# A change to a kernel

A Trainium2 kernel in raw Bass. Each change is traced through the code before it is run; then its result is given, and at the end why.

## The inputs

From the reference program:

~~~python
kernel_name = 'mk_decoder_postln_d1_seqx_r8_0bb897'
~~~

The reference program's inputs, by name, type and shape:

~~~text
x: float32 [8, 256, 128]
ctx_1024: float32 [8, 1601, 128]
L0_attn_Wq: float32 [128, 128]
L0_attn_Wk: float32 [128, 128]
L0_attn_Wv: float32 [128, 128]
L0_attn_Wp: float32 [128, 128]
L0_attn_pos_emb_k: float32 [256, 8]
L0_xattn_Wq: float32 [128, 128]
L0_xattn_Wk: float32 [128, 128]
L0_xattn_Wv: float32 [128, 128]
L0_xattn_Wo: float32 [128, 128]
L0_ffn_Wr: float32 [128, 8]
L0_ffn_W1: float32 [8, 128, 512]
L0_ffn_W2: float32 [8, 512, 128]
~~~

## The kernel

This version passes the check below. Parts that the changes do not touch are left out, as marked.

~~~python
import concourse.bass as bass
from concourse import mybir
from contextlib import ExitStack
def decoder_layer(nc, x, ctx_in, w_self, pos_emb, w_cross, w_router, w1, w2, out):
    f32, bf16, i32 = mybir.dt.float32, mybir.dt.bfloat16, mybir.dt.int32
    ALU = mybir.AluOpType
    ACT = mybir.ActivationFunctionType
    AX = mybir.AxisListType.X
    P = 128
    B, S, D = x.shape
    TK = ctx_in.shape[1]
    HD = pos_emb.shape[1]
    H = D // HD
    R = pos_emb.shape[0] // 2
    E, _, FF = w1.shape
    ST = S // P
    TT = -(-TK // P)
    LAST0 = TK - P
    OVER = (TT - 1) * P - LAST0
    TP = -(-TK // 4) * 4
    CAP = int(1.25 * B * S / E)
    SCALE = float(HD) ** -0.5
    EPS = 1e-5
    G = 4
    HG = H // G
    NP = 3
    KR = NP * NP * HD
    KM = KR + NP
    V1 = HD + 1
    LAG = 6
    SLOTS = -(-TT // 2)
    BLK = SLOTS * H
    NCH = 4
    C0 = [TK * c // NCH for c in range(NCH + 1)]
# ... lines 35 to 37 left out
    NTOK = B * ST
# ... lines 39 to 42 left out
    for s in range(16):
        for k in range(SLOTS):
# ... lines 45 to 58 left out
            if 6 <= s <= 9 and k in (3, 6):
                use(s, k, ("kp", "vp")[(s - 6) // 2], 2 * ((s - 6) % 2) + (k == 6))
# ... lines 61 to 65 left out
    assert NU % 2 == 0
    index = {(n, a): u for u, (_, _, n, a) in enumerate(uses)}
    slot_uses = {}
    for s, k, n, a in uses:
        slot_uses.setdefault((s, k), []).append((n, a))
    ctx = ExitStack()
    with ctx:
        def sb(name, shape, dt=f32):
# ... lines 74 to 82 stand in the diff
        d_rel = nc.dram_tensor("d_rel", (G, ST, P, HG * RW), f32).ap()
        d_so = nc.dram_tensor("d_so", (B, H, V1, S), f32).ap()
        d_o = nc.dram_tensor("d_o", (B, H, V1, S), f32).ap()
        d_disp = nc.dram_tensor("d_disp", (E * CAP, D), f32).ap()
        d_eout = nc.dram_tensor("d_eout", (E * CAP, D), f32).ap()
        ident = sb("ident", [P, P])
        ones_bf = sb("ones_bf", [P, P], bf16)
        upper = sb("upper", [P, P], bf16)
        vmask = sb("vmask", [P, 1])
        minus_half = sb("minus_half", [P, NTOK])
        rank = sb("rank", [P, E])
# ... lines 94 to 97 left out
        etab = bias_raw[0:HD, 13 * D:17 * D]
        etmp = bias_raw[0:HD, 17 * D:21 * D]
        epart = bias_raw[0:HD, 21 * D:27 * D].bitcast(bf16).rearrange("p (c r) -> p c r", c=NP)
        wT = sb("wT", [P, 8, D])
        WQ, WK, WV, WP, XQ, XK, XV, XO = range(8)
        wr = sb("wr", [P, E])
        posr = sb("posr", [P, 2, HD])
        estack = sb("estack", [KR, 4 * P], bf16)
# ... lines 106 to 108 left out
        sq = sb("sq", [KR, H, S], bf16)
        sk = sb("sk", [KR, H, S], bf16)
        sv = sb("sv", [P, ST, H, V1])
# ... lines 112 to 127 left out
        ctxs = sb("ctxs", [P, TT, D])
        ctxT = sb("ctxT", [P, TK])
        k32 = sb("k32", [P, TP])
        tmp32 = sb("tmp32", [P, TP])
        kp = sb("kp", [P, NP, TP], bf16)
        qkp, qp = kp[:, :, 0:2 * S], kp[:, :, 0:S]
        vst = sb("vst", [P, G, TT, HG, V1])
        ks_raw = sb("ks_raw", [P, H * TP], bf16)
        ks = ks_raw[0:KM, :].rearrange("p (h t) -> p h t", h=H)
        qs = sb("qs", [KM, H, S], bf16)
        vb = sb("vb", [P, G, TT, HG, V1])
# ... lines 139 to 142 left out
        mp = sb("mp", [HG * ST, NP, P], bf16)
# ... lines 144 to 155 left out
        pe_ = sb("pe_", [P, ST, E])
        pmx = sb("pmx", [P, ST])
        psm = sb("psm", [P, ST])
        oh = sb("oh", [P, ST, E])
        okk = sb("okk", [P, ST])
        ohb = sb("ohb", [P, ST, E], bf16)
        acc = sb("acc", [P, 2, E], bf16)
        cum = sb("cum", [P, ST, E])
# ... lines 164 to 172 left out
        NR = -(-CAP // P)
        FT = FF // P
        ks32, over = ks_raw[:].bitcast(f32), [0]
        def later(*shape):
            n, at = 1, over[0]
            for d in shape:
                n *= d
            over[0] += n
            assert over[0] <= H * TP // 2
            names = "abc"[:len(shape)]
            return ks32[:, at:at + n].rearrange(f"p ({' '.join(names)}) -> p {' '.join(names)}",
                                                **dict(zip(names, shape)))
        w1s = later(2, FF)
        w2s = later(2, FT * D).rearrange("p i (f d) -> p i f d", f=FT)
        ein = later(2, NR, D)
        einT = later(2, CAP)
        hT = later(2, FT, CAP)
        eo = later(2, NR, D)
        comb = later(NTOK, D)
        st3 = sb("st3", [P, NTOK, 6])
        mv3 = sb("mv3", [P, NTOK, 2])
        rs3 = sb("rs3", [P, NTOK])
        banks = [ctx.enter_context(nc.psum_tensor(f"bank{i}", [P, 512], f32)) for i in range(8)]
        b_sc = banks[0:2]
        b_mx = banks[2:4]
# ... lines 198 to 209 stand in the diff
        s_zero = sem("dispatch_zeroed")
        s_x = sem("x_loaded")
        s_ctx = sem("ctx_loaded")
        s_full = [sem("side_bank0_written"), sem("side_bank1_written")]
        s_read = [sem("side_bank0_read"), sem("side_bank1_read")]
        s_sqp = sem("self_parts_steps")
        s_sqd = sem("self_parts_stored")
        s_sst = sem("self_stacks_loaded")
# ... lines 218 to 231 left out
        s_qp = sem("q_parts_steps")
        s_qd = sem("q_parts_stored")
        s_kp = sem("k_parts_steps")
        s_kd = sem("k_parts_stored")
        s_ql = [sem(f"q_stack_loaded_{g}") for g in range(G)]
        s_kl = [sem(f"k_stack_loaded_{g}") for g in range(G)]
# ... lines 238 to 260 left out
        s_disp = sem("dispatch_rows_ready")
        s_x2c = sem("x2_kept")
        s_sct = sem("tokens_dispatched")
        s_ew = [sem("expert_weights_loaded_0"), sem("expert_weights_loaded_1")]
        s_et = sem("expert_rows_transposed")
        s_etc = sem("expert_rows_kept")
        s_eh = sem("expert_hidden_written")
        s_ehs = sem("expert_hidden_kept_scalar")
# ... lines 269 to 275 stand in the diff
        s_res = sem("result_ready")
        s_out = sem("output_stored")
        s_passed = {e: sem(f"waits_passed_{n}") for e, n in (
            (mybir.EngineType.SP, "sp"), (mybir.EngineType.Pool, "pool"), (mybir.EngineType.DVE, "dve"))}
        def wait_alone(eng, s, v):
            eng.wait_ge(s, v).then_inc(s_passed[eng.engine], 1)
        def wait(eng, s, v):
            if isinstance(v, int):
                if v > 0:
                    eng.wait_ge(s, v)
            elif eng.engine in (mybir.EngineType.SP, mybir.EngineType.Pool):
                wait_alone(eng, s, v)
            else:
                eng.wait_ge(s, v)
        class Steps:
            def __init__(self, eng, s, per, alone=False):
                self.eng, self.s, self.per, self.k, self.alone = eng, s, per, 0, alone
            def link(self, b, ins):
                self.k = self.k % self.per + 1
                ins.then_inc(self.s, 1)
                if self.alone and not isinstance(b, int):
# ... lines 297 to 318 left out
        def run(eng, maxima, attend, finish, side, maxt):
            def period(b, prev=True, cur=True, nxt=True):
                for s in range(H):
                    for k in range(SLOTS):
# ... lines 323 to 336 left out
            for s in range(H):
                for k in range(SLOTS):
                    side(0, s, k)
            period(0, prev=False)
            with eng.Fori(1, B - 1) as b:
                period(b)
            period(B - 1, nxt=False)
            period(B, cur=False, nxt=False)
# ... lines 345 to 347 left out
        NPC = 4
# ... lines 349 to 351 left out
        def _(sp):
# ... lines 353 to 355 left out
            sp.dma_start(posr[:], pos_emb.rearrange("(r p) d -> p r d", p=P)).then_inc(s_win, 16)
            wait(sp, s_ep, NPC)
            sp.dma_start(d_e.rearrange("a d r -> d a r"), epart[:]).then_inc(s_ed, 16)
            wait(sp, s_ed, 16)
            for c in range(NP):
                sp.dma_start(estack[c * NP * HD:(c + 1) * NP * HD, :],
                             d_e.rearrange("a d r -> (a d) r")).then_inc(s_est, 16)
            wait(sp, s_const, NCONST)
# ... lines 364 to 387 stand in the diff
                    sp.dma_start(xin[:], x[bass.ds(b, 1)].rearrange("o (t p) d -> p (o t) d", p=P)
                                 ).then_inc(s_x, 16)
                    for n in (2, 3):
                        wait_full(sp, b - 1, "ctxT", n)
                    sp.dma_start(ctxs[:, 0:TT - 1, :], ctx_in[bass.ds(b, 1), 0:(TT - 1) * P, :]
# ... lines 393 to 409 stand in the diff
                            for n in (2, 3):
                                wait_read(sp, b, "qe", g * 8 + st * HG + n)
                            wait(sp, s_bias[g % 2][st], 16 * (2 * (b - 1) + g // 2 + 1))
                            sp.dma_start(d_rel[g, st], qe[:, st]).then_inc(s_rel[g % 2][st], 16)
                    if (s, k) == ((3, 1), (4, 1), (6, 1), (8, 1))[g]:
                        wait(sp, s_z, ST * (H * b + HG * (g - 1)))
                        for st in range(ST):
                            wait(sp, s_rel[g % 2][st], 16 * (2 * b + g // 2 + 1))
                            sp.dma_start(bias[:, g % 2, st],
                                         bass.AP(tensor=d_rel.tensor, offset=(g * ST + st) * P * HG * RW + P,
# ... lines 420 to 428 left out
                if k == SLOTS - 1:
# ... lines 430 to 436 left out
            def store(b, raw, scratch, p, done):
                sp.dma_start(scratch[bass.ds(b, 1), 2 * p:2 * p + 2].rearrange("o h e s -> e (o h) s"),
                             raw[:, p % 2]).then_inc(done[p % 2], 16)
            def spread(b, num, den, scratch, stored, done):
                for i in range(2):
                    wait(sp, stored[i], 16 * H // 4 * (b + 1))
                sp.dma_start(num[:], scratch[bass.ds(b, 1), :, 0:HD].rearrange("o h d s -> (o h) d s")
                             ).then_inc(done, 16)
                sp.dma_start(den[:], scratch[bass.ds(b, 1), :, HD].rearrange("o h s -> (o h) s").unsqueeze(1)
                             .to_broadcast([H, HD, S])).then_inc(done, 16)
# ... lines 447 to 450 left out
            def maxima(b, s, k):
                if (s, k) == (1, SLOTS - 1):
                    stacks(b, 2)
                if (s, k) == (5, SLOTS - 1):
                    stacks(b, 3)
                if k == 4 and s in (HG, 2 * HG, 3 * HG):
                    rows(b, s // HG - 1)
            def finish(b, s, k):
                if (s, k) == (0, 4):
                    rows(b, G - 1)
# ... lines 461 to 465 left out
            def rows(b, g):
                wait(sp, s_md, 16 * (G * b + g + 1))
                sp.dma_start(qs[KR:KM, g * HG:(g + 1) * HG, :].rearrange("r h s -> r (h s)"),
                             d_m[bass.ds(b, 1), :, g * HG:(g + 1) * HG]
                             .rearrange("o c h t s -> (o c) (h t s)")).then_inc(s_ml[g], 16)
            run(sp, maxima, attend, finish, side, nothing)
            wait(sp, s_pv, B * BLK)
# ... lines 473 to 479 stand in the diff
                                 ).then_inc(s_ew[i], 16)
                    wait(sp, s_sct, 16 * NTOK)
                    for r in range(NR):
# ... lines 483 to 493 stand in the diff
            for j in range(0, NTOK, 4):
                wait(sp, s_res, j // 4 + 1)
                sp.dma_start(out.rearrange("b (t p) d -> p (b t) d", p=P)[:, j:j + 4, :],
                             comb[:, j:j + 4, :]).then_inc(s_out, 16)
            wait(sp, s_out, 16 * NTOK // 4)
        @block.gpsimd
        def _(pool):
            nc.gpsimd.memset(ident[:], 0.0).then_inc(s_const, 1)
            nc.gpsimd.memset(upper[:], 1.0).then_inc(s_const, 1)
            nc.gpsimd.memset(vmask[:], 1.0).then_inc(s_const, 1)
            nc.gpsimd.memset(zeros[:], 0.0).then_inc(s_const, 1)
            nc.gpsimd.iota(rank[:], pattern=[[-1, E]], base=E, channel_multiplier=0,
# ... lines 506 to 511 left out
            nc.gpsimd.affine_select(out=vmask[:], in_=vmask[:], compare_op=ALU.is_ge, fill=0.0, base=-OVER,
                                    pattern=[[0, 1]], channel_multiplier=1).then_inc(s_const, 1)
            nc.gpsimd.memset(minus_half[:], -0.5)
            nc.gpsimd.memset(ones_bf[:], 1.0).then_inc(s_const, 1)
            def deviation(n, mv, rs, step, done):
                nc.gpsimd.tensor_scalar(rs, mv, EPS, None, ALU.add).then_inc(step, 1)
                wait(pool, step, n + 1)
                nc.gpsimd.tensor_tensor(rs, rs, minus_half[:, 0:rs.shape[1]], ALU.pow).then_inc(done, 1)
            def split(b, src, tmp, part, steps):
                steps.link(b, nc.gpsimd.tensor_copy(part(0), src))
                steps.link(b, nc.gpsimd.tensor_tensor(tmp, src, part(0), ALU.subtract))
# ... lines 523 to 551 stand in the diff
                if (s, k) == (13, 5):
# ... lines 553 to 562 stand in the diff
                wait(pool, s_m32, G * b + g + 1)
                wait(pool, s_md, 16 * (G * b + g))
                split(G * b + g, m32[:], mt[:], lambda a: mp[:, a, :], m_steps)
                pool.dma_start(d_m[bass.ds(b, 1), :, g * HG:(g + 1) * HG].rearrange("o c h t s -> (h t) (o c) s"),
                               mp[:]).then_inc(s_md, 16)
            def finish(b, s, k):
                if (s, k) == (7, 6):
                    wait(pool, s_mv2, b + 1)
                    deviation(b, mv2[:, :, 1], rs2[:], s_rch[1], s_rs2)
                if (s, k) == (10, 4):
                    wait(pool, s_disp, b + 1)
                    wait(pool, s_zero, 16 * (E * CAP // (5 * P)))
                    for st in range(ST):
                        nc.gpsimd.indirect_dma_start(
                            out=d_disp, out_offset=bass.IndirectOffsetOnAxis(ap=slot_i[:, st:st + 1], axis=0),
                            in_=x2[:, st, :], in_offset=None, bounds_check=E * CAP - 1,
                            oob_is_err=False).then_inc(s_sct, 16)
                    nc.gpsimd.tensor_copy(xall[:, bass.ds(b * ST, ST), :], x2[:])
                    nc.gpsimd.tensor_copy(slots[:, bass.ds(b * ST, ST)], slot_i[:])
                    nc.gpsimd.tensor_copy(fac[:, bass.ds(b * ST, ST)], fac1[:]).then_inc(s_x2c, 1)
                    wait(pool, s_sct, 16 * ST * (b + 1))
            run(pool, nothing, nothing, finish, side, maxt)
            wait(pool, s_x2c, B)
            wait(pool, s_pv, B * BLK)
# ... lines 587 to 593 stand in the diff
                    in_offset=bass.IndirectOffsetOnAxis(ap=slots[:, j:j + 1], axis=0),
                    bounds_check=E * CAP - 1, oob_is_err=False).then_inc(s_g, 16)
            wait(pool, s_g, 16 * NTOK)
            for n in range(NTOK // 4):
                wait(pool, s_mv3, n + 1)
                deviation(n, mv3[:, 4 * n:4 * n + 4, 1], rs3[:, 4 * n:4 * n + 4], s_rch[2], s_rs3)
        @block.scalar
        def _(act):
# ... lines 602 to 608 left out
            def side(b, s, k):
                for name, arg in slot_uses.get((s, k), ()):
                    if name == "xT":
                        keep(b, name, arg, xT[:], S)
                    if name == "qk":
                        wait(act, s_qp, NPC * b)
                        keep(b, name, arg, qk32[:], 2 * S)
                    if name == "ctxT":
# ... lines 617 to 619 left out
                        else:
                            nc.scalar.copy(ctxT[:, (TT - 1) * P:TK], bank[:, OVER:P]).then_inc(read, 1)
                    if name == "kp":
                        keep(b, name, arg, k32[:, C0[arg]:C0[arg + 1]], C0[arg + 1] - C0[arg])
# ... lines 624 to 628 left out
                    if name == "x1T":
                        keep(b, name, arg, x1T[:], S)
                    if name == "cq":
                        keep(b, name, arg, q32, S)
                if 4 <= s <= 11 and k in (3, 4):
                    h = 2 * (s - 4) + k - 3
                    act.wait_ge(s_nb, H * b + h + 1)
                    for st in range(ST):
# ... lines 637 to 642 stand in the diff
                wait(act, s_pv, n - 1)
# ... lines 644 to 651 stand in the diff
                    wait(act, s_od[h // 2 % 2], 16 * (H // 4 * b + h // 4))
                nc.scalar.copy(oraw[:, h // 2 % 2, h % 2, :],
                               b_o[h % 2 * 32:h % 2 * 32 + V1, 0:S]).then_inc(s_oc, 1)
            def maxt(b, g):
                act.wait_ge(s_mT, G * b + g + 1)
                wait(act, s_mp, NPC * (G * b + g))
                nc.scalar.copy(m32[:], b_fin[0:HG * ST, 0:P]).then_inc(s_m32, 1)
            def finish(b, s, k):
                if (s, k) == (6, 0):
                    keep_head(b, H - 1)
# ... lines 662 to 668 left out
            def experts(e2):
                for i in range(2):
                    e = e2 * 2 + i
                    act.wait_ge(s_et, e + 1)
                    nc.scalar.copy(einT[:, i, :], banks[0][:, 0:CAP]).then_inc(s_etc, 1)
                    for f in range(0, FT, 2):
                        act.wait_ge(s_eh, e * FT + f + 1)
                        nc.scalar.activation(hT[:, i, f, :], banks[1 + f][:, 0:CAP], ACT.Relu).then_inc(s_ehs, 1)
            experts(0)
            with act.Fori(1, E // 2) as e2:
                experts(e2)
        @block.vector
# ... lines 681 to 703 stand in the diff
                steps.link(b, last)
                for t in tiles:
                    last = nc.vector.bn_aggr(mv[:, t, :], stats[:, t, :])
                last.then_inc(done, 1)
            def normalize(y, mv, rs, dst, tiles):
                for t in tiles:
                    last = nc.vector.tensor_scalar(dst[:, t, :], y[:, t, :], mv[:, t, 0:1], rs[:, t:t + 1],
                                                   ALU.subtract, ALU.mult)
                return last
            def side(b, s, k):
                if (s, k) == (12, 5):
                    dve.wait_ge(s_son, 32 * (b + 1))
                    dch.link(b, nc.vector.reciprocal(soden[:], soden[:]))
                    nc.vector.tensor_tensor(soT[:], sonum[:], soden[:], ALU.mult).then_inc(s_so, 1)
                for name, arg in slot_uses.get((s, k), ()):
                    if name == "v":
                        bank, read = wait_full(dve, b, name, arg)
                        nc.vector.tensor_copy(sv[:, :, :, 0:HD],
                                              bank[:, 0:ST * D].rearrange("p (t h d) -> p t h d", t=ST, h=H)
                                              ).then_inc(read, 1)
                    if name == "vp":
                        wait(dve, s_vl[G - 1], 16 * b)
                        bank, read = wait_full(dve, b, name, arg)
                        for t in range(4 * arg, min(4 * arg + 4, TT)):
                            src = bank[:, (t % 4) * D:(t % 4 + 1) * D].rearrange("p (g h d) -> p g h d", g=G, h=HG)
                            if t < TT - 1:
                                last = nc.vector.tensor_copy(vst[:, :, t, :, 0:HD], src)
                            else:
                                last = nc.vector.tensor_scalar(vst[:, :, t, :, 0:HD], src, vmask[:, 0:1], None,
                                                               ALU.mult)
                        last.then_inc(read, 1)
                    if name == "sc":
# ... lines 736 to 748 left out
                        nc.vector.tensor_scalar(snb[:, h, :], smx[:, h, :], -SCALE, None, ALU.mult).then_inc(s_nb, 1)
# ... lines 750 to 769 left out
            def maxima(b, h, k):
                for i in ((k,) if k < SLOTS - 1 else (k, k + 1)):
# ... lines 772 to 775 left out
                if k == SLOTS - 1 and h % HG == HG - 1:
# ... lines 777 to 780 left out
            def finish(b, s, k):
                if (s, k) == (7, 1):
                    dve.wait_ge(s_on, 32 * (b + 1))
                    fch.link(b, nc.vector.reciprocal(oden[:], oden[:]))
                    nc.vector.tensor_tensor(oT[:], onum[:], oden[:], ALU.mult).then_inc(s_or, 1)
                if (s, k) == (7, 5):
                    dve.wait_ge(s_fw, NF * b + 1)
                    dve.wait_ge(s_x1c, b + 1)
                    nc.vector.tensor_tensor(y2[:], b_fin[:, 0:ST * D].rearrange("p (t d) -> p t d", t=ST),
                                            xall[:, bass.ds(b * ST, ST), :], ALU.add).then_inc(s_fr, 1)
# ... lines 791 to 795 left out
                if (s, k) == (9, 0):
                    dve.wait_ge(s_fw, NF * b + 3)
                    logits = b_fin[:, 0:ST * E].rearrange("p (t e) -> p t e", t=ST)
                    fch.link(b, nc.vector.tensor_reduce(lmx[:], logits, AX, ALU.max))
                    nc.vector.tensor_tensor(pe_[:], logits, lmx[:].unsqueeze(2).to_broadcast([P, ST, E]),
                                            ALU.subtract).then_inc(s_fr, 1)
                if (s, k) == (9, 3):
# ... lines 803 to 805 left out
                    fch.link(b, nc.vector.tensor_tensor(oh[:], pe_[:], pmx[:].unsqueeze(2).to_broadcast([P, ST, E]),
                                                        ALU.is_equal))
                    fch.link(b, nc.vector.tensor_tensor(oh[:], oh[:],
                                                        rank[:].unsqueeze(1).to_broadcast([P, ST, E]), ALU.mult))
                    nc.vector.reciprocal(psm[:], psm[:])
                    fch.link(b, nc.vector.tensor_reduce(okk[:], oh[:], AX, ALU.max))
                    nc.vector.tensor_tensor(fac1[:], pmx[:], psm[:], ALU.mult)
                    nc.vector.tensor_tensor(ohb[:], oh[:], okk[:].unsqueeze(2).to_broadcast([P, ST, E]),
                                            ALU.is_equal).then_inc(s_oh, 1)
                if (s, k) == (10, 2):
                    dve.wait_ge(s_fw, NF * b + 4)
                    nc.vector.tensor_tensor(cum[:], b_fin[:, 0:ST * E].rearrange("p (t e) -> p t e", t=ST), ohb[:],
                                            ALU.mult).then_inc(s_fr, 1)
                    dve.wait_ge(s_fr, NF * b + 4)
                    nc.vector.tensor_reduce(pos[:], cum[:], AX, ALU.add)
                    fch.link(b, nc.vector.tensor_tensor(acc[:, 0], acc[:, 0], ohb[:, 0, :], ALU.add))
                    nc.vector.tensor_scalar(kept[:], pos[:], float(CAP), None, ALU.is_le)
                    nc.vector.tensor_scalar(base[:], okk[:], -float(CAP), float(E * CAP - 1), ALU.mult, ALU.add)
                    fch.link(b, nc.vector.tensor_tensor(acc[:, 0], acc[:, 0], ohb[:, 1, :], ALU.add))
                    nc.vector.tensor_tensor(base[:], base[:], pos[:], ALU.add)
                    fch.link(b, nc.vector.tensor_scalar(koff[:], kept[:], -OOB, OOB, ALU.mult, ALU.add))
                    nc.vector.tensor_scalar(fac1[:], fac1[:], -1.0, None, ALU.add)
                    fch.link(b, nc.vector.tensor_tensor(slot_i[:], base[:], koff[:], ALU.add))
                    fch.link(b, nc.vector.tensor_tensor(fac1[:], fac1[:], kept[:], ALU.mult))
                    nc.vector.tensor_scalar(fac1[:], fac1[:], 1.0, None, ALU.add).then_inc(s_disp, 1)
            run(dve, maxima, nothing, finish, side, nothing)
            def experts(e2):
                for i in range(2):
                    e = e2 * 2 + i
                    for f in range(1, FT, 2):
# ... lines 836 to 841 stand in the diff
                                          banks[5 + i][:, 0:full * D].rearrange("p (t d) -> p t d", t=full)
                                          ).then_inc(s_eo, 1)
                    n = CAP - full * P
                    nc.vector.tensor_copy(eo[0:n, i, full, :], banks[5 + i][0:n, full * D:(full + 1) * D]
                                          ).then_inc(s_eo, 1)
            experts(0)
            with dve.Fori(1, E // 2) as e2:
                experts(e2)
            cch = Steps(dve, s_cch, 2)
            for n in range(NTOK // 4):
                tiles = range(4 * n, 4 * n + 4)
                dve.wait_ge(s_g, 16 * NTOK)
                for t in tiles:
                    last = nc.vector.scalar_tensor_tensor(comb[:, t, :], comb[:, t, :], fac[:, t:t + 1],
                                                          xall[:, t, :], ALU.mult, ALU.add)
# ... lines 857 to 862 left out
        def _(pe):
            pe.wait_ge(s_const, NCONST)
            pe.wait_ge(s_win, 16 * 10)
            for w in range(8):
                last = nc.tensor.transpose(banks[w // 4][:, (w % 4) * D:(w % 4 + 1) * D], wraw[:, w, :], ident[:])
                if w % 4 == 3:
                    last.then_inc(s_wt, 1)
            for r in range(2):
# ... lines 871 to 877 stand in the diff
                if name == "xT":
                    pe.wait_ge(s_x, 16 * (b + 1))
                if name == "ctxT" and arg == 0:
                    pe.wait_ge(s_ctx, 32 * (b + 1))
                if name == "qk":
                    wait_read(pe, b, "xT")
                if name == "kp" and arg == 0:
                    for n in (2, 3):
                        wait_read(pe, b, "ctxT", n)
                if name == "qe" and arg == 0:
                    pe.wait_ge(s_sst, 16 * (1 + NP) * (b + 1))
                    pe.wait_ge(s_est, 16 * NP)
# ... lines 890 to 912 left out
                if name == "ctxT":
                    for t in range(4 * arg, min(4 * arg + 4, TT)):
                        last = nc.tensor.transpose(bank[:, (t % 4) * P:(t % 4 + 1) * P], ctxs[:, t, :], ident[:])
                if name == "kp":
                    last = mm(bank[:, 0:C0[arg + 1] - C0[arg]], wT[:, XK, :], ctxT[:, C0[arg]:C0[arg + 1]])
                if name == "vp":
                    for t in range(4 * arg, min(4 * arg + 4, TT)):
                        t0 = t * P if t < TT - 1 else LAST0
                        last = mm(bank[:, (t % 4) * D:(t % 4 + 1) * D], ctxT[:, t0:t0 + P], wT[:, XV, :])
                if name == "qe":
                    g, st, n = arg // 8, arg % 8 // HG, arg % HG
                    e0 = (ST - 1 - st) * P
                    last = mm(bank[:, 0:RW], sq[:, g * HG + n, st * P:(st + 1) * P], estack[:, e0:e0 + RW])
                if name == "sc":
                    for st in range(ST):
                        last = mm(bank[:, st * S:(st + 1) * S], sq[:, arg, st * P:(st + 1) * P], sk[:, arg, :])
# ... lines 929 to 933 left out
                if name == "pv":
                    for n in range(2):
                        for jt in range(ST):
                            last = mm(bank[0:V1, n * S:(n + 1) * S], sv[:, jt, 2 * arg + n, :],
# ... lines 938 to 941 left out
                if name == "x1T":
                    for st in range(ST):
                        last = nc.tensor.transpose(bank[:, st * P:(st + 1) * P], x1[:, st, :], ident[:])
                if name == "cq":
                    last = mm(bank[:, 0:S], wT[:, XQ, :], x1T[:])
                last.then_inc(full, 1)
            def side(b, s, k):
# ... lines 949 to 958 stand in the diff
                    mm(b_mx[i % 2][:, 0:C0[c + 1] - C0[c]], qs[0:KR, h, st * P:(st + 1) * P],
                       ks[0:KR, h, C0[c]:C0[c + 1]]).then_inc(s_l1, 1)
            def maxt(b, g):
                pe.wait_ge(s_nm, G * b + g + 1)
                wait(pe, s_m32, G * b + g)
                if g in (1, 2):
                    wait(pe, s_fr, NF * (b - 1) + (1 if g == 1 else NF))
# ... lines 966 to 968 left out
            def scores(b, h, k):
                n = b * BLK + h * SLOTS + k
                i, g = h * SLOTS + k, h // HG
# ... lines 972 to 974 left out
                for t in range(2 * k, min(2 * k + 2, TT)):
                    t0 = t * P if t < TT - 1 else LAST0
                    last = mm(b_sc[i % 2][:, (t % 2) * S:(t % 2 + 1) * S], ks[:, h, t0:t0 + P], qs[:, h, :])
                last.then_inc(s_l2, 1)
            def attend(b, h, k):
                n = b * BLK + h * SLOTS + k
                i, g = h * SLOTS + k, h // HG
                if isinstance(b, int) and (b, h, k) == (0, 0, 0):
                    scores(b, h, k)
                if k < SLOTS - 1:
                    scores(b, h, k + 1)
                elif h < H - 1:
                    scores(b, h + 1, 0)
                elif not (isinstance(b, int) and b == B - 1):
# ... lines 989 to 994 left out
                for t in range(2 * k, min(2 * k + 2, TT)):
                    last = mm(b_o[h % 2 * 32:h % 2 * 32 + V1, 0:S], vb[:, g, t, h % HG, :],
                              pr[:, i % 2, (t % 2) * S:(t % 2 + 1) * S], start=t == 0, stop=t == TT - 1, shared=True)
                last.then_inc(s_pv, 1)
            def finish(b, s, k):
                def bank_free(j, maxima_done):
                    if j:
                        wait(pe, s_fr, NF * b + j)
                    if maxima_done is not None:
# ... lines 1004 to 1016 left out
                if (s, k) == (8, 6):
                    bank_free(2, None)
                    for st in range(ST):
                        last = mm(b_fin[:, st * E:(st + 1) * E], x2T[:, st * P:(st + 1) * P], wr[:])
                    last.then_inc(s_fw, 1)
                if (s, k) == (10, 1):
                    pe.wait_ge(s_oh, b + 1)
                    bank_free(3, None)
                    mm(b_fin[:, 0:E], upper[:], ohb[:, 0, :], stop=False)
                    mm(b_fin[:, 0:E], ones_bf[:], acc[:, 0], start=False)
                    mm(b_fin[:, E:2 * E], upper[:], ohb[:, 1, :], stop=False)
                    mm(b_fin[:, E:2 * E], ones_bf[:], ohb[:, 0, :], start=False, stop=False)
                    mm(b_fin[:, E:2 * E], ones_bf[:], acc[:, 0], start=False).then_inc(s_fw, 1)
            def last_maxt(b, n):
                if isinstance(b, int) and b == B - 1:
                    return G * B
                return G * (b + 1) + n
            run(pe, maxima, attend, finish, side, maxt)
            def experts(e2):
                for i in range(2):
                    e = e2 * 2 + i
                    pe.wait_ge(s_ew[i], 16 * (2 + NR) * (e2 + 1))
                    wait(pe, s_etc, e)
                    for r in range(NR):
                        n = min(P, CAP - r * P)
                        last = nc.tensor.transpose(banks[0][:, r * P:r * P + n], ein[0:n, i, r, :], ident[0:n, 0:n])
                    last.then_inc(s_et, 1)
                    pe.wait_ge(s_etc, e + 1)
                    wait(pe, s_ehs, e * (FT // 2))
                    wait(pe, s_ehv, e * (FT // 2))
                    for f in range(FT):
                        mm(banks[1 + f][:, 0:CAP], w1s[:, i, f * P:(f + 1) * P], einT[:, i, :]).then_inc(s_eh, 1)
                    pe.wait_ge(s_ehs, (e + 1) * (FT // 2))
                    pe.wait_ge(s_ehv, (e + 1) * (FT // 2))
                    wait(pe, s_eo, 2 * e)
                    for r in range(NR):
                        n = min(P, CAP - r * P)
                        for f in range(FT):
                            last = mm(banks[5 + i][0:n, r * D:(r + 1) * D], hT[:, i, f, r * P:r * P + n],
                                      w2s[:, i, f, :], start=f == 0, stop=f == FT - 1)
                    last.then_inc(s_eow, 1)
            experts(0)
            with pe.Fori(1, E // 2) as e2:
                experts(e2)
_INS = ['x', 'ctx_1024', 'L0_attn_Wq', 'L0_attn_Wk', 'L0_attn_Wv', 'L0_attn_Wp', 'L0_attn_pos_emb_k',
        'L0_xattn_Wq', 'L0_xattn_Wk', 'L0_xattn_Wv', 'L0_xattn_Wo', 'L0_ffn_Wr', 'L0_ffn_W1', 'L0_ffn_W2']
def kernel(**inputs):
# ... lines 1064 to 1069 left out
    for name in _INS:
        a = _np.ascontiguousarray(inputs[name])
        arrays[f"in_{name}_dram"] = a
        ap[name] = nc.dram_tensor(f"in_{name}_dram", a.shape, _mybir.dt.from_np(a.dtype), kind="ExternalInput").ap()
    out = nc.dram_tensor("out_0_dram", inputs["x"].shape, _mybir.dt.float32, kind="ExternalOutput").ap()
# ... lines 1075 to 1080 left out
~~~

## The check

Each version is built for the chip and then run in the instruction-level simulator with its race detector on. The run must end, and the outputs must be finite and agree with the reference within bounds. A version can fail by a data race, a semaphore race, a deadlock, NaN or inf, wrong values, a read of memory that it has not written, or a refusal by the build. The simulator fills memory that was never written with NaN and refuses most reads of bytes that still belong to an earlier tile.

## Change 1, to the kernel above

~~~diff
--- before.py
+++ after.py
@@ -74,9 +74,9 @@
             return ctx.enter_context(nc.sbuf_tensor(name, shape, dt))
         def sem(name):
             return ctx.enter_context(nc.semaphore(name))
-        d_sq = nc.dram_tensor("d_sq", (B, NP, NP, HD, H, S), bf16).ap()
+        d_sq = nc.dram_tensor("d_sq", (B, NP, HD, H, S), bf16).ap()
         d_sk = nc.dram_tensor("d_sk", (B, NP, HD, H, S), bf16).ap()
-        d_q = nc.dram_tensor("d_q", (B, NP, NP, HD, H, S), bf16).ap()
+        d_q = nc.dram_tensor("d_q", (B, NP, HD, H, S), bf16).ap()
         d_k = nc.dram_tensor("d_k", (B, NP, HD, H, TP), bf16).ap()
         d_m = nc.dram_tensor("d_m", (B, NP, H, ST, P), bf16).ap()
         d_e = nc.dram_tensor("d_e", (NP, HD, 4 * P), bf16).ap()
@@ -198,12 +198,14 @@
         b_o = banks[4]
         b_side = banks[5:7]
         b_fin = banks[7]
+        NET = 4
         NCONST = 9
         s_win = sem("weights_loaded")
         s_const = sem("constants_made")
         s_wt = sem("weights_transposed")
         s_wtc = sem("weight_transposes_kept")
         s_etab = sem("position_table_steps")
+        s_ones = sem("ones_made")
         s_ep = sem("position_parts_steps")
         s_ed = sem("position_parts_stored")
         s_est = sem("position_stack_loaded")
@@ -269,7 +271,7 @@
         s_ehv = sem("expert_hidden_kept_vector")
         s_eow = sem("expert_output_written")
         s_eo = sem("expert_output_kept")
-        s_es = sem("expert_output_stored")
+        s_es = [sem("expert_output_stored_0"), sem("expert_output_stored_1")]
         s_cc = sem("combination_rows_filled")
         s_g = sem("combination_rows_gathered")
         s_cch = sem("combination_vector_steps")
@@ -364,24 +366,34 @@
             for c in range(E * CAP // (5 * P)):
                 sp.dma_start(d_disp[c * 5 * P:(c + 1) * 5 * P].rearrange("(p a) d -> p (a d)", p=P),
                              zeros[:]).then_inc(s_zero, 16)
+            def store_part(b, scratch, part, c, steps, done):
+                if steps is not None:
+                    wait(sp, steps, NPC * b + (1, 3, 4)[c])
+                sp.dma_start(scratch[bass.ds(b, 1), c].rearrange("o d h s -> h (o d) s"), part).then_inc(done, 16)
+            def load_by_first(b, rows, scratch, done):
+                for c in range(NP):
+                    sp.dma_start(rows[c * NP * HD:(c + 1) * NP * HD].rearrange("r h s -> r (h s)"),
+                                 scratch[bass.ds(b, 1), c].rearrange("o d h s -> (o d) (h s)").unsqueeze(0)
+                                 .to_broadcast([NP, HD, rows.shape[1] * rows.shape[2]])).then_inc(done, 16)
+            def load_by_second(b, rows, scratch, done):
+                sp.dma_start(rows.rearrange("r h s -> r (h s)"),
+                             scratch[bass.ds(b, 1)].rearrange("o a d h s -> (o a d) (h s)").unsqueeze(0)
+                             .to_broadcast([NP, NP * HD, rows.shape[1] * rows.shape[2]])).then_inc(done, 16)
             def stacks(b, g, q=True, kv=True):
                 wait(sp, s_pv, (b - 1) * BLK + (g + 1) * HG * SLOTS)
                 if kv:
+                    wait(sp, s_ones, 2)
                     wait(sp, s_kd, 16 * NP * (b + 1))
-                    for c in range(NP):
-                        sp.dma_start(ks[c * NP * HD:(c + 1) * NP * HD, g * HG:(g + 1) * HG, :]
-                                     .rearrange("r h t -> r (h t)"),
-                                     d_k[bass.ds(b, 1), :, :, g * HG:(g + 1) * HG, :]
-                                     .rearrange("o a d h t -> (o a d) (h t)")).then_inc(s_kl[g], 16)
+                    load_by_second(b, ks[0:KR, g * HG:(g + 1) * HG, :], d_k[:, :, :, g * HG:(g + 1) * HG, :],
+                                   s_kl[g])
                     for n in (2, 3):
                         wait_read(sp, b, "vp", n)
                     sp.dma_start(vb[:, g].rearrange("p t h e -> p (t h e)"),
                                  vst[:, g].rearrange("p t h e -> p (t h e)")).then_inc(s_vl[g], 16)
                 if q:
-                    wait(sp, s_qd, 16 * NP * NP * (b + 1))
-                    sp.dma_start(qs[0:KR, g * HG:(g + 1) * HG, :].rearrange("r h s -> r (h s)"),
-                                 d_q[bass.ds(b, 1), :, :, :, g * HG:(g + 1) * HG, :]
-                                 .rearrange("o c a d h s -> (o c a d) (h s)")).then_inc(s_ql[g], 16)
+                    wait(sp, s_qd, 16 * NP * (b + 1))
+                    load_by_first(b, qs[0:KR, g * HG:(g + 1) * HG, :], d_q[:, :, :, g * HG:(g + 1) * HG, :],
+                                  s_ql[g])
             def side(b, s, k):
                 if (s, k) == (0, 0):
                     wait(sp, s_mv1, b)
@@ -393,17 +405,21 @@
                                  .rearrange("o (t p) d -> p (o t) d", p=P)).then_inc(s_ctx, 16)
                     sp.dma_start(ctxs[:, TT - 1, :], ctx_in[bass.ds(b, 1), LAST0:TK, :]
                                  .rearrange("o p d -> (o p) d")).then_inc(s_ctx, 16)
-                if (s, k) == (1, 0):
-                    wait(sp, s_sqd, 16 * (NP * NP + NP) * (b + 1))
+                if (s, k) == (0, 6):
+                    for c in range(NP):
+                        store_part(b, d_sq, qkp[:, c, 0:S], c, s_sqp, s_sqd)
+                        store_part(b, d_sk, qkp[:, c, S:2 * S], c, None, s_sqd)
+                    wait(sp, s_sqd, 16 * 2 * NP * (b + 1))
                     for arg in (H - 2, H - 1):
                         wait_full(sp, b - 1, "sc", arg)
-                    sp.dma_start(sq[:].rearrange("r h s -> r (h s)"),
-                                 d_sq[bass.ds(b, 1)].rearrange("o c a d h s -> (o c a d) (h s)")
-                                 ).then_inc(s_sst, 16)
+                    load_by_first(b, sq[:], d_sq, s_sst)
+                    load_by_second(b, sk[:], d_sk, s_sst)
+                if (s, k) == (8, 2):
                     for c in range(NP):
-                        sp.dma_start(sk[c * NP * HD:(c + 1) * NP * HD].rearrange("r h s -> r (h s)"),
-                                     d_sk[bass.ds(b, 1)].rearrange("o a d h s -> (o a d) (h s)")
-                                     ).then_inc(s_sst, 16)
+                        store_part(b, d_k, kp[:, c, :], c, s_kp, s_kd)
+                if (s, k) == (13, 6):
+                    for c in range(NP):
+                        store_part(b, d_q, qp[:, c, :], c, s_qp, s_qd)
                 for g in range(G):
                     for st in range(ST):
                         if (s, k) == ((2 + g, 3), (3 + g, 0))[st]:
@@ -473,7 +489,7 @@
             def experts(e2):
                 for i in range(2):
                     e = e2 * 2 + i
-                    wait(sp, s_eow, e)
+                    wait(sp, s_eow, e - 1)
                     sp.dma_start(w1s[:, i, :], w1[bass.ds(e, 1)].rearrange("o d f -> (o d) f")
                                  ).then_inc(s_ew[i], 16)
                     sp.dma_start(w2s[:, i], w2[bass.ds(e, 1)].rearrange("o (t p) d -> p (o t) d", p=P)
@@ -483,11 +499,6 @@
                         n = min(P, CAP - r * P)
                         sp.dma_start(ein[0:n, i, r, :], d_disp[bass.ds(e * CAP + r * P, n), :]
                                      ).then_inc(s_ew[i], 16)
-                    wait(sp, s_eo, 2 * (e + 1))
-                    for r in range(NR):
-                        n = min(P, CAP - r * P)
-                        sp.dma_start(d_eout[bass.ds(e * CAP + r * P, n), :], eo[0:n, i, r, :]
-                                     ).then_inc(s_es, 16)
             experts(0)
             with sp.Fori(1, E // 2) as e2:
                 experts(e2)
@@ -523,29 +534,20 @@
                 steps.link(b, nc.gpsimd.tensor_copy(part(1), tmp))
                 steps.link(b, nc.gpsimd.tensor_tensor(part(2), tmp, part(1), ALU.subtract))
             esteps = Steps(pool, s_ep, NPC)
-            wait(pool, s_etab, 6)
+            wait(pool, s_etab, NET)
             split(0, etab[:], etmp[:], lambda a: epart[:, a, :], esteps)
             self_steps, q_steps = Steps(pool, s_sqp, NPC), Steps(pool, s_qp, NPC)
             k_steps, m_steps = Steps(pool, s_kp, NPC), Steps(pool, s_mp, NPC)
             def side(b, s, k):
                 if (s, k) == (0, 5):
                     wait_read(pool, b, "qk")
-                    wait(pool, s_qd, 16 * NP * NP * b)
+                    wait(pool, s_qd, 16 * NP * b)
                     split(b, qk32[:], tmp32[:, 0:2 * S], lambda a: qkp[:, a, :], self_steps)
-                    for c in range(NP):
-                        for a in range(NP):
-                            pool.dma_start(d_sq[bass.ds(b, 1), c, a].rearrange("o d h s -> h (o d) s"),
-                                           qkp[:, c, 0:S]).then_inc(s_sqd, 16)
-                        pool.dma_start(d_sk[bass.ds(b, 1), c].rearrange("o d h s -> h (o d) s"),
-                                       qkp[:, c, S:2 * S]).then_inc(s_sqd, 16)
                 if (s, k) == (8, 1):
                     for n in (2, 3):
                         wait_read(pool, b, "kp", n)
-                    wait(pool, s_sqd, 16 * (NP * NP + NP) * (b + 1))
+                    wait(pool, s_sqd, 16 * 2 * NP * (b + 1))
                     split(b, k32[:], tmp32[:], lambda a: kp[:, a, :], k_steps)
-                    for c in range(NP):
-                        pool.dma_start(d_k[bass.ds(b, 1), c].rearrange("o d h t -> h (o d) t"),
-                                       kp[:, c, :]).then_inc(s_kd, 16)
                 if (s, k) == (13, 0):
                     wait(pool, s_mv1, b + 1)
                     deviation(b, mv1[:, :, 1], rs1[:], s_rch[0], s_rs1)
@@ -553,10 +555,6 @@
                     wait_read(pool, b, "cq")
                     wait(pool, s_kd, 16 * NP * (b + 1))
                     split(b, q32, tmp32[:, 0:S], lambda a: qp[:, a, :], q_steps)
-                    for c in range(NP):
-                        for a in range(NP):
-                            pool.dma_start(d_q[bass.ds(b, 1), c, a].rearrange("o d h s -> h (o d) s"),
-                                           qp[:, c, :]).then_inc(s_qd, 16)
                     wait(pool, s_x1, 1 * (b + 1))
                     nc.gpsimd.tensor_copy(xall[:, bass.ds(b * ST, ST), :], x1[:]).then_inc(s_x1c, 1)
             def maxt(b, g):
@@ -587,7 +585,19 @@
             nc.gpsimd.tensor_copy(comb[:].rearrange("p t d -> p (t d)"),
                                   xall[:].rearrange("p t d -> p (t d)")).then_inc(s_cc, 1)
             wait(pool, s_cc, 1)
-            wait(pool, s_es, 16 * NR * E)
+            def experts(e2):
+                for i in range(2):
+                    e = e2 * 2 + i
+                    wait(pool, s_eo, 2 * (e + 1))
+                    for r in range(NR):
+                        n = min(P, CAP - r * P)
+                        pool.dma_start(d_eout[bass.ds(e * CAP + r * P, n), :], eo[0:n, i, r, :]
+                                       ).then_inc(s_es[i], 16)
+            experts(0)
+            with pool.Fori(1, E // 2) as e2:
+                experts(e2)
+            for i in range(2):
+                wait(pool, s_es[i], 16 * NR * E // 2)
             for j in range(NTOK):
                 nc.gpsimd.indirect_dma_start(
                     out=comb[:, j, :], out_offset=None, in_=d_eout,
@@ -637,6 +647,17 @@
                         nc.scalar.activation(zp[:, h % 2, st, :], zp[:, h % 2, st, :], ACT.Exp,
                                              bias=snb[:, h, st:st + 1], scale=SCALE).then_inc(s_sp, 1)
             def attend(b, h, k):
+                if isinstance(b, int) and (b, h, k) == (0, 0, 0):
+                    probs(b, h, k)
+                if k < SLOTS - 1:
+                    probs(b, h, k + 1)
+                elif h < H - 1:
+                    probs(b, h + 1, 0)
+                elif not (isinstance(b, int) and b == B - 1):
+                    probs(b + 1, 0, 0)
+                if k == 2 and h:
+                    keep_head(b, h - 1)
+            def probs(b, h, k):
                 n = b * BLK + h * SLOTS + k
                 w = S * min(2, TT - 2 * k)
                 act.wait_ge(s_l2, n + 1)
@@ -644,8 +665,6 @@
                 i = h * SLOTS + k
                 nc.scalar.activation(pr[:, i % 2, 0:w], b_sc[i % 2][:, 0:w], ACT.Exp,
                                      scale=SCALE).then_inc(s_pr, 1)
-                if k == 2 and h:
-                    keep_head(b, h - 1)
             def keep_head(b, h):
                 act.wait_ge(s_pv, b * BLK + (h + 1) * SLOTS)
                 if h % 2 == 0:
@@ -681,23 +700,22 @@
         def _(dve):
             dch, fch = Steps(dve, s_dch, NDC, alone=True), Steps(dve, s_fch, NFC, alone=True)
             dve.wait_ge(s_const, NCONST)
-            nc.vector.memset(ks[64:KM, :, :], 1.0)
-            nc.vector.memset(k32[:, TK:TP], 0.0)
-            nc.vector.memset(acc[:], 0.0)
-            nc.vector.memset(sv[:, :, :, HD], 1.0)
-            nc.vector.memset(vst[:, :, :, :, HD], 1.0).then_inc(s_etab, 1)
-            dve.wait_ge(s_etab, 1)
-            nc.vector.tensor_scalar(vst[:, :, TT - 1, :, HD],
-                                    vst[:, :, TT - 1, :, HD],
-                                    vmask[:, 0:1], None, ALU.mult).then_inc(s_etab, 1)
             dve.wait_ge(s_wt, 3)
             pT_neg, pT_pos = banks[2][0:HD, P:2 * P], banks[2][0:HD, 0:P]
             nc.vector.tensor_scalar(etab[:, P:2 * P], pT_neg, 2.0, None, ALU.mult).then_inc(s_etab, 1)
             nc.vector.tensor_scalar(etab[:, 2 * P:3 * P], pT_pos, 2.0, None, ALU.mult).then_inc(s_etab, 1)
-            dve.wait_ge(s_etab, 4)
+            dve.wait_ge(s_etab, 2)
             nc.vector.tensor_copy(etab[:, 0:P], etab[:, P:P + 1].to_broadcast([HD, P])).then_inc(s_etab, 1)
             nc.vector.tensor_copy(etab[:, 3 * P:4 * P],
                                   etab[:, 3 * P - 1:3 * P].to_broadcast([HD, P])).then_inc(s_etab, 1)
+            nc.vector.memset(sv[:, :, :, HD], 1.0)
+            nc.vector.memset(k32[:, TK:TP], 0.0)
+            nc.vector.memset(acc[:], 0.0)
+            nc.vector.memset(vst[:, :, :, :, HD], 1.0).then_inc(s_ones, 1)
+            dve.wait_ge(s_ones, 1)
+            nc.vector.tensor_scalar(vst[:, :, TT - 1, :, HD], vst[:, :, TT - 1, :, HD],
+                                    vmask[:, 0:1], None, ALU.mult)
+            nc.vector.memset(ks[64:KM, :, :], 1.0).then_inc(s_ones, 1)
             def moments(b, steps, y, stats, mv, done, tiles):
                 for t in tiles:
                     last = nc.vector.bn_stats(stats[:, t, :], y[:, t, :])
@@ -836,6 +854,7 @@
                         dve.wait_ge(s_eh, e * FT + f + 1)
                         nc.vector.tensor_scalar(hT[:, i, f, :], banks[1 + f][:, 0:CAP], 0.0, None,
                                                 ALU.max).then_inc(s_ehv, 1)
+                    wait(dve, s_es[i], 16 * NR * e2)
                     dve.wait_ge(s_eow, e + 1)
                     full = CAP // P
                     nc.vector.tensor_copy(eo[:, i, 0:full, :],
@@ -871,7 +890,6 @@
                 last = nc.tensor.transpose(banks[2][0:HD, r * P:(r + 1) * P], posr[:, r, :], ident[:])
             last.then_inc(s_wt, 1)
             pe.wait_ge(s_wtc, 2)
-            pe.wait_ge(s_etab, 6)
             def mm(dst, lhsT, rhs, start=True, stop=True, shared=False):
                 return nc.tensor.matmul(dst, lhsT, rhs, start=start, stop=stop, skip_group_check=shared)
             def product(b, name, arg):
@@ -949,10 +967,12 @@
                 for name, arg in slot_uses.get((s, k), ()):
                     product(b, name, arg)
             def maxima(b, h, k):
+                if isinstance(b, int) and (b, h, k) == (0, 0, 0):
+                    pe.wait_ge(s_etab, NET)
                 if k == 0 and h % HG == 0:
                     g = h // HG
-                    pe.wait_ge(s_kl[g], 16 * NP * (b + 1))
-                    pe.wait_ge(s_ql[g], 16 * (b + 1))
+                    pe.wait_ge(s_kl[g], 16 * (b + 1))
+                    pe.wait_ge(s_ql[g], 16 * NP * (b + 1))
                 for i in ((k,) if k < SLOTS - 1 else (k, k + 1)):
                     st, c = i // NCH, i % NCH
                     wait(pe, s_l1r, NL1 * b + 8 * h + i - 1)
~~~

### Trace

1. Hunks in order.
- `d_sq`, `d_q` lose one NP axis.
- `NET = 4`, semaphore `s_ones` added; `s_es` becomes two semaphores.
- SP: `store_part`, `load_by_first`, `load_by_second`; `stacks` rewritten (`s_kl`, `s_ql`, `s_qd` counts); block (1,0) moves to (0,6); stores of `d_k` at (8,2) and `d_q` at (13,6).
- SP experts: `s_eow` wait is `e - 1`; `d_eout` stores leave.
- Pool: `s_etab` wait is NET; scratch stores leave; `s_qd`, `s_sqd` counts change; expert stores arrive.
- Scalar: `probs` runs one block ahead in `attend`.
- Vector: memsets move after the position table; new wait on `s_es[i]`.
- PE: `s_etab` wait moves to `maxima`; stack counts change.

2. Do the stacks hold the same rows? From the shapes, ST=2, SLOTS=7; H=16 and HD=8 fit D=P=128, so NP=3 gives KR=72. `load_by_first` fills rows `c*24` to `c*24+23` with part c, repeated three times over eight rows: row (c,a,d) is part c, as the old `(o c a d)` copy gave. `load_by_second` repeats 24 rows (a,d) three times: row (c,a,d) is part a, as the old c loop gave. In `d_k[..., g*HG:(g+1)*HG, :]`, h and t merge at stride TP, and a,d merge at H*TP. The source is [3,24,n] against [72,n]; `den[:]` already takes a [H,HD,S] broadcast. A repeated DMA source is allowed by the Trainium skill's DMA page. Same contents, legal form.

3. Are parts stored too early? `split` links part(0), tmp, part(1), part(2): values 1 to 4 per pass. `store_part` waits `NPC*b + (1,3,4)[c]`: 1, 3, 4 at b=0; 9, 11, 12 at b=2. Each names the link that wrote that part. The `d_sk` store with `None` follows the matching `d_sq` wait on the same queue. Closed.

4. Can `kp`, shared by `qkp` and `qp`, be overwritten during a store?
- Self stores: 2*NP=6 DMAs, 96 per b; pool at (8,1) waits `16*2*NP*(b+1)`.
- Key stores: 3 DMAs, 48; pool at (13,5) waits `16*NP*(b+1)`.
- Query stores: 48; pool at (0,5) of the next b waits `16*NP*b`.
Each wait needs the complete count, which the skill's DMA page requires, since partial counts do not name bytes. Next-round increments start only after pool's following split, so no later DMA fills the count. Closed.

5. Do consumers' counts match? `s_sst` gets 3+1 DMAs, and PE waits `16*(1+NP)*(b+1)`. `s_kl[g]` gets one: `16*(b+1)`. `s_ql[g]` gets three: `16*NP*(b+1)`. `sq`, `sk` are overwritten at (0,6) only after `wait_full` on the last two `sc` products. Stacks still wait on `s_pv`. They agree.

6. Can SP's new blocking positions make a cycle? At (0,6) SP waits for pool's (0,5), whose `s_qd` need comes from SP's earlier (13,6). At (8,2) it waits for pool's (8,1), which needs `s_sqd` from SP's (0,6). At (13,6) it waits for pool's (13,5), which needs `s_kd` from (8,2). Stacks in `side` run at k=SLOTS-1, after the store block in program text; their exact s values are left out. The printed links point backwards.

7. Moved memsets: who orders `k32[:, TK:TP]` before pool reads it at (8,1)? Pool now waits only `s_etab` 4, before that memset, so this is open. Pool then waits for `kp` reads 2 and 3. `s_read` is counted per side bank, and earlier `v` and `pt` reads there are made by Vector after its whole preamble. The bank parity and wait helper are left out, but `kp` uses 2 and 3 cover both banks, so those counts include a Vector read. `sv` ones are likewise behind Vector's `v` read.
The `ks` memset on rows 64 to 74 collides with loads into rows 0 to 71; `wait(sp, s_ones, 2)` precedes them, and the second increment is on that memset. The `vst` scale waits `s_ones` 1 after the fill and precedes that increment on Vector. `acc` is Vector's own until `s_oh`.

8. Bank 2: Vector reads the transposed positions there at `s_etab` 1 and 2, then copies at 3 and 4. PE formerly waited 6 at once; now it waits NET=4 at `maxima(0,0,0)`. That is the first printed write into `b_mx`; prologue products use banks 5 and 6. Pool's split also waits 4, after all four table quarters. No collision remains.

9. Does `probs` ahead by one deadlock? PE's slot n issues scores n+1, then PV n. Scalar's slot n runs probs n+1, needing `s_l2` n+2 and `s_pv` n, that is PV n-1 from PE's previous slot. PV n needs probs n, done in Scalar's previous slot. First trip: probs 0 then 1, with scores 0 and 1 both issued. Middle n=6: head 1 block 0, issued by PE's `scores(b, h + 1, 0)`. Last of b: `probs(b + 1, 0, 0)`, mirrored by PE; at int B-1 both skip. `pr` slot parity survives, since BLK=112 is even. `pr` overwrite of n+1 waits PV n-1, its previous reader. `keep_head` at k=2 needs only the preceding head. At a group edge scores need `rows`, which depends on `maxt` on earlier maxima slots; part of that period code is left out, but PE already blocked there before PV.

10. Experts. SP waits `s_eow >= e-1`: skipped for e=0,1; for e=2 it needs expert 0 done, the last reader of buffer 0; for e=E-1 it needs expert E-3. `ein`, `w1s`, `w2s` all alternate on i. Pool waits `s_eo` 2(e+1), covering both Vector copies, then stores NR pieces on `s_es[i]`. Vector waits `16*NR*e2` before reusing `eo[:, i]`: 0 first, then one expert's stores. Pool's final wait is `16*NR*E//2` on each, so the gather sees all rows. Pool's earlier waits precede the expert phase, and SP no longer waits on `s_eo`. No cycle.

11. Weighing: the new DMAs on SP are plain same-dtype copies, legal there; two extra semaphores are small. The riskiest access is pool's read of the `k32` padding, closed by the cumulative side-bank read count through Vector, `wait_read(pool, b, "kp", n)`; next is the `ks` memset, closed by `wait(sp, s_ones, 2)`. No fault stands, so the forecast is a pass, with residual doubt over the left-out slot order.

Verdict before the run: it passes the check (chance of passing: 83 in 100).

### Result

The version passed the check.

## Why change 1 passed

A near version failed with a data race:

~~~text
RaceCondition: Single-core race (core 0)
WRITE(ks_raw) without proper synchronization with prior op READ(ks_raw) that updates expert_output_stored to 16, but this WRITE only waited on expert_output_stored >= 0. The prior op is SDMA packets on SWDGE queue 0 (qPoolDynamic) engines 0,1,2,3,4,5,6,7,8,9,10,11,12,13,14,15 (#48 on engine 0).
Prior Instruction I-1515 :  PL DMACopy wait:S[expert_output_kept]>=2 out=[dt.float32@d_eout_set:[[128, 128], [1, 128]]] in=[dt.float32@ks_raw_set+6016:[[12832, 128], [1, 128]]] queue=qPoolDynamic mode=Copy oob_is_err=True cce_op=AluOpType.bypass single_packet=False ant_dge_precooked=False  update:S[expert_output_stored]+=16
[cut]
~~~

From that version to this one:

~~~diff
--- before.py
+++ after.py
@@ -272,5 +272,5 @@
         s_eow = sem("expert_output_written")
         s_eo = sem("expert_output_kept")
-        s_es = sem("expert_output_stored")
+        s_es = [sem("expert_output_stored_0"), sem("expert_output_stored_1")]
         s_cc = sem("combination_rows_filled")
         s_g = sem("combination_rows_gathered")
@@ -490,5 +490,5 @@
                 for i in range(2):
                     e = e2 * 2 + i
-                    wait(sp, s_eow, e)
+                    wait(sp, s_eow, e - 1)
                     sp.dma_start(w1s[:, i, :], w1[bass.ds(e, 1)].rearrange("o d f -> (o d) f")
                                  ).then_inc(s_ew[i], 16)
@@ -593,9 +593,10 @@
                         n = min(P, CAP - r * P)
                         pool.dma_start(d_eout[bass.ds(e * CAP + r * P, n), :], eo[0:n, i, r, :]
-                                       ).then_inc(s_es, 16)
+                                       ).then_inc(s_es[i], 16)
             experts(0)
             with pool.Fori(1, E // 2) as e2:
                 experts(e2)
-            wait(pool, s_es, 16 * NR * E)
+            for i in range(2):
+                wait(pool, s_es[i], 16 * NR * E // 2)
             for j in range(NTOK):
                 nc.gpsimd.indirect_dma_start(
@@ -854,4 +855,5 @@
                         nc.vector.tensor_scalar(hT[:, i, f, :], banks[1 + f][:, 0:CAP], 0.0, None,
                                                 ALU.max).then_inc(s_ehv, 1)
+                    wait(dve, s_es[i], 16 * NR * e2)
                     dve.wait_ge(s_eow, e + 1)
                     full = CAP // P
~~~

The weak place is the reuse of `eo`. Expert e and expert e+2 share `eo[:, i]`, and the change moves the `d_eout` stores that read it from SP to Pool.

In the kernel before the change nothing on Vector waited for those stores. They sat on SP's queue ahead of the loads for expert e+2, and Vector reaches its copy only after PE has waited for those loads on `s_ew[i]`. The DMA page says that when a later descriptor of one queue of one engine completes, an earlier one has finished reading. That is the likely protection. On Pool's queue it is gone.

The near version shows the gap. I-1515 is Pool's store after `expert_output_kept>=2`, so expert 0's, reading `ks_raw`, where `eo` lies. The later WRITE "only waited on expert_output_stored >= 0". The message does not print the writer; it is likely Vector's copy for expert 2.

Here `wait(dve, s_es[i], 16 * NR * e2)` stands before that copy. Each trip adds NR increments of 16 to each `s_es[i]`: the value waited for is 0 at e2=0 and 16·NR at e2=1, exactly the stores of expert 0 for i=0 and of expert 1 for i=1. One semaphore per half keeps the other expert's increments out of the count, and the next store out of that half waits for Vector's copy through `s_eo`. The rule that decides the case is in the message: a write needs synchronization with the earlier read of the same bytes, here a wait for that read's increment.

The trace in hindsight. Step 10 decided it: it names the wait `16*NR*e2` before the reuse of `eo[:, i]`, and its counts recompute. It does not say what had protected `eo` while SP issued the stores. Step 11 ranked the `k32` padding and the `ks` memset as riskiest; the near run failed on `ks_raw`, most likely its `eo` part.

Step 9 is false in one clause: "`keep_head` at k=2 needs only the preceding head". `keep_head` also has `wait(act, s_od[h // 2 % 2], 16 * (H // 4 * b + h // 4))` for even heads.

Step 7 rested on left-out bank parity and wait helpers, steps 6 and 9 on the left-out period order. The pass settles those doubts for the simulator; the chip was not run.

To carry over. When DMA stores move from one issuing queue to another, check what ordered the next overwrite of their source buffer. If it was the old queue's order with later loads, the overwrite needs another order after the stores; here that is the overwriting engine's wait on the stores' own semaphore, counted per buffer half.
